# A change to a kernel

A Trainium2 kernel in raw Bass. Each change is traced through the code before it is run; then its result is given, and at the end why.

## The inputs

From the reference program:

~~~python
kernel_name = 'mk_adaln_d1_jaxref_r4_9c84b6'
~~~

The reference program's inputs, by name, type and shape:

~~~text
L0_attn_X: float32 [4, 512, 512]
L0_attn_W_in: float32 [1536, 512]
L0_attn_b_in: float32 [1536]
L0_attn_W_out: float32 [512, 512]
L0_attn_b_out: float32 [512]
L0_ffn_gate_w: float32 [64, 512]
L0_ffn_gu_w: float32 [64, 256, 512]
L0_ffn_dp_w: float32 [64, 512, 128]
L0_ffn_sh_gate_w: float32 [128, 512]
L0_ffn_sh_up_w: float32 [128, 512]
L0_ffn_sh_down_w: float32 [512, 128]
L0_ffn_sh_gate1_w: float32 [1, 512]
L0_c: float32 [4, 512]
L0_wmod: float32 [512, 3072]
~~~

## The kernel

This version passes the check below. Parts that the changes do not touch are left out, as marked.

~~~python
from contextlib import ExitStack
import numpy as np
import concourse.bass as bass
from concourse import mybir
ALU = mybir.AluOpType
ACT = mybir.ActivationFunctionType
F32 = mybir.dt.float32
BF16 = mybir.dt.bfloat16
I32 = mybir.dt.int32
U32 = mybir.dt.uint32
P = 128
BATCH = 4
SEQ = 512
D = 512
KC = D // P
TPB = SEQ // P
TOKENS = BATCH * SEQ
TILES = TOKENS // P
ROT = D // 2
HALF = ROT // 2
EXPERTS = 64
TOPK = 8
# ... lines 23 to 26 left out
WSLOTS = 4
SLOT_COLS = TOKENS // P
PAIRS = TOKENS * TOPK
XW = D + EXPERTS
EXPERT_TILES = TOKENS * TOPK // P + EXPERTS
PLAN = EXPERT_TILES + 8
ROUND = 8
AHEAD = 7
YBUFS = 4
ROUNDS = EXPERT_TILES // ROUND
assert AHEAD <= ROUND == PLAN - EXPERT_TILES
DUMMY_COL = EV * SLOT_COLS
BACK = 5
EARLY = 2
LATE = TOPK - EARLY
# ... lines 42 to 49 left out
    def __init__(self, sem, start=0):
        self.sem, self.start, self.n = sem, start, 0
# ... lines 52 to 55 left out
def build(nc, x_in, w_in, b_col, b_row, w_out, b_out, gates, experts, c_t, w_mod, tables, rope_rows,
# ... lines 57 to 63 left out
    with ctx:
        def sb(name, shape, dt=F32):
            return ctx.enter_context(nc.sbuf_tensor(name, shape, dt))
        def sem(name):
            return ctx.enter_context(nc.semaphore(name))
        x = sb("x", [P, TILES * D])
        front = sb("front", [P, KC * NMOD * D])
# ... lines 71 to 104 left out
        pair = sb("pair", [P, TILES, TOPK], I32)
# ... lines 106 to 112 left out
        mean_var = sb("mean_var", [P, TILES, 2])
        rstd = sb("rstd", [P, TILES])
        shift = sb("shift", [P, TILES])
        std = sb("std", [P, TILES])
# ... lines 117 to 126 left out
        topv = sb("topv", [P, TPB, TOPK])
# ... lines 128 to 137 left out
        gate_sh = sb("gate_sh", [P, TILES])
# ... lines 139 to 141 left out
        ktop = sb("ktop", [P, TILES, TOPK])
        spot = sb("spot", [P, TPB, TOPK], I32)
        spot_p = sb("spot_p", [P, TPB, TOPK], I32)
        spot_c = sb("spot_c", [P, TPB, TOPK], I32)
        place = [sb(f"place{i}", [P, TPB, TOPK], I32) for i in range(2)]
# ... lines 147 to 152 left out
        cum = sb("cum", [EV, 1])
        past = sb("past", [EV, PLAN])
        plan_f = sb("plan_f", [1, 2, PLAN])
        plan = sb("plan", [1, 2, PLAN], I32)
        cum_i = sb("cum_i", [1, EV], I32)
        rounds_f = sb("rounds_f", [1, 1])
        rounds_i = sb("rounds_i", [1, 1], I32)
        xg = [front[:, i * XW:(i + 1) * XW] for i in range(ROUND)]
        gid = sb("gid", [P, ROUND], I32)
        sid = sb("sid", [P, ROUND], I32)
        wgt = sb("wgt", [P, ROUND])
        xT = [h2T[:, i, :].rearrange("p (k t) -> p k t", k=KC) for i in range(4)]
        act, inter, iT = ([region[5][:, (2 * j + i) * P:(2 * j + i + 1) * P] for i in range(2)] for j in range(3))
        yb = [region[4][:, i * D:(i + 1) * D] for i in range(YBUFS)]
        back_at = [((0, 1, 2), (9, 10, 11)), ((3, 4, 5), (12, 13, 14)), ((6, 7, 8), (23, 24, 25)),
                   ((16, 17, 18), (26, 27, 28)), ((20, 21, 22), (29, 30, 31))]
        back_half = [[(wqkv if h[0] >= 20 else front)[:, (h[0] % 20) * D:(h[0] % 20 + LATE // 2) * D]
                      .rearrange("p (k d) -> p k d", k=LATE // 2) for h in halves] for halves in back_at]
        back = [[half[:, k, :] for half in halves for k in range(LATE // 2)] for halves in back_half]
        early = ([wo[:, i, :] for i in range(4)] + [xn[:, i, :] for i in range(4)] + [h2[:, i, :] for i in range(4)]
                 + [rows_a[:, i, :] for i in range(3)] + [rows_b[:, i, :] for i in range(2)] + [bias_kv[:, i, :] for i in range(2)]
                 + [r[:, 2 * i:2 * i + 2, :].rearrange("p a c -> p (a c)") for r in (kcos, ksin) for i in range(2)]
                 + [qcos[:, :], qsin[:, :], shared_act[:, :], shared_inter[:, :]]
                 + [shared_w[:, i * D:(i + 1) * D] for i in range(3)] + [region[5][:, i * D:(i + 1) * D] for i in (2, 3)])
        early = [early[k * TILES:(k + 1) * TILES] for k in range(EARLY)]
        assert all(len(e) == TILES for e in early)
        modr = [h2[0:BATCH, 0:3, :], h2T[0:BATCH, 0:3, :]]
        bout_r = h2[0:BATCH, 3, :]
        first = [h2T[0:BATCH, 3, :], shared_inter[0:BATCH, :]]
        mod_t = [shared_w[0:BATCH, i * D:(i + 1) * D] for i in range(3)]
        bank = [ctx.enter_context(nc.psum_tensor(f"bank{i}", [P, 512], F32)) for i in range(8)]
        mod_bank = [bank[m][0:BATCH, :] for m in (0, 1, 4, 6, 7, 0)]
        s_const = sem("s_const")
        s_cT = sem("s_cT")
        s_small = sem("s_small")
        s_wmod_part = [sem(f"s_wmod0_{k}") for k in range(KC)]
        s_wmod = [sem(f"s_wmod{i}") for i in range(NMOD)]
        s_x0 = sem("s_x0")
        s_x1 = sem("s_x1")
        s_xrest = sem("s_xrest")
        s_win = [sem("s_win_q"), sem("s_win_k"), sem("s_win_v")]
        s_att = sem("s_att")
        s_late = sem("s_late")
        s_modw = sem("s_modw")
        s_rows_a = sem("s_rows_a")
        s_rows_b = sem("s_rows_b")
        s_rows_g = sem("s_rows_g")
        s_prefill = sem("s_prefill")
        s_h2w = sem("s_h2w")
# ... lines 202 to 207 stand in the diff
        s_mod = sem("s_mod")
        s_modv = sem("s_modv")
        s_modT = sem("s_modT")
        s_modr = sem("s_modr")
        s_first = sem("s_first")
        s_cst = sem("s_cst")
        s_v = sem("s_v")
        s_vl = sem("s_vl")
        s_va = sem("s_va")
        s_vb = sem("s_vb")
        s_vq = sem("s_vq")
        s_vc = sem("s_vc")
        s_vd = sem("s_vd")
        s_mv = sem("s_mv")
        s_xn = sem("s_xn")
        s_pres = sem("s_pres")
        s_res = sem("s_res")
        s_tpA = sem("s_tpA")
        s_hT = sem("s_hT")
        s_kv = sem("s_kv")
        s_kvr = sem("s_kvr")
        s_kro = sem("s_kro")
        s_ksq = sem("s_ksq")
        s_kvp = sem("s_kvp")
        s_rn = sem("s_rn")
        s_q = sem("s_q")
        s_qT = sem("s_qT")
        s_qro = sem("s_qro")
        s_as = sem("s_as")
        s_ar = sem("s_ar")
        s_arow = sem("s_arow")
        s_woa = sem("s_woa")
        s_o = sem("s_o")
        s_or = sem("s_or")
        s_mv2 = sem("s_mv2")
        s_xn2 = sem("s_xn2")
        s_h2m = sem("s_h2m")
        s_shw = sem("s_shw")
        s_shg = sem("s_shg")
        s_shs = sem("s_shs")
        s_shi = sem("s_shi")
        s_shd = sem("s_shd")
        s_sht = sem("s_sht")
        s_shx = sem("s_shx")
        s_h2 = sem("s_h2")
        s_tpC = sem("s_tpC")
        s_h2T = sem("s_h2T")
        s_g = sem("s_g")
        s_gate = sem("s_gate")
# ... lines 257 to 274 left out
        s_gid = sem("s_gid")
# ... lines 276 to 296 left out
        x_tiles = x[:, :].rearrange("p (g d) -> p g d", g=TILES)
        h2_view = h2_rows[:, 0:D].rearrange("(b i p) d -> b p i d", i=TPB, p=P)
        w_view = h2_rows[:, D:XW].rearrange("(b i p) e -> b p i e", i=TPB, p=P)
        y_view = y_rows[:, :].rearrange("(g p k) d -> g p k d", p=P, k=TOPK)
# ... lines 301 to 307 left out
        LAST = BATCH - 1
        KEPT, HELD = 1, 2
        h2T_of = {0: h2T, KEPT: hT, HELD: h2T, LAST: xn}
        gate_banks = {0: 2, KEPT: 2, HELD: 4, LAST: 0}
        down_banks = {0: (2, 3, 2, 3), KEPT: (2, 3, 6, 7), HELD: (4, 5, 2, 3), LAST: (0, 1, 6, 7)}
        act_of = {0: shared_act[:, :], KEPT: shared_act[:, :], HELD: kv[:, 0, :], LAST: kv[:, 1, :]}
        inter_of = {0: shared_inter[:, :], KEPT: shared_inter[:, :], HELD: kv[:, 2, :], LAST: kv[:, 3, :]}
# ... lines 315 to 326 left out
        def _(sp):
# ... lines 328 to 349 left out
                for m in range(3):
                    sp.dma_start(rows_a[:, m, :], mod_row(m, b)).then_inc(s_rows_a, 16)
            def load_rows_b(b):
                for m in range(2):
                    sp.dma_start(rows_b[:, m, :], mod_row(3 + m, b)).then_inc(s_rows_b, 16)
            def store_rows(half):
                sp.wait_ge(s_modr, half + 1)
                sp.dma_start(mod_rows[:, :].rearrange("b (m d) -> b m d", m=NMOD)[:, 3 * half:3 * half + 3, :],
                             modr[half]).then_inc(s_modw, 16)
                sp.wait_ge(s_modw, 16 * (half + 1))
            store_rows(0)
            load_rows_a(0)
            sp.dma_start(x_tiles[:, TPB:2 * TPB, :], x_view[1]).then_inc(s_x1, 16)
            for m in range(3, NMOD):
                load_wmod(m)
            for b in range(2, BATCH):
                sp.dma_start(x_tiles[:, b * TPB:(b + 1) * TPB, :], x_view[b]).then_inc(s_xrest, 16)
            store_rows(1)
            load_rows_b(0)
            for b in range(BATCH):
                sp.dma_start(rows_g[:, b, :], mod_row(5, b)).then_inc(s_rows_g, 16)
            sp.dma_start(shared_w[:, :], experts[0]).then_inc(s_shw, 16)
            sp.wait_ge(s_fill, 3)
            sp.dma_start(slots[:, :].rearrange("(p c) w -> p (c w)", p=P), tbl[:, 0:EXPERTS * SLOT_COLS]).then_inc(s_prefill, 16)
            def next_rows_a(b):
                sp.wait_ge(s_woa, KC * b)
                sp.wait_ge(s_res, TPB * b)
                load_rows_a(b)
            next_rows_a(1)
            for b in range(BATCH):
                if b == KEPT:
                    sp.wait_ge(s_h2T, KC * (KEPT + 1))
                    sp.dma_start(h2t_kept[:, :], h2T[:, :, :].rearrange("p c s -> p (c s)")).then_inc(s_kept, 16)
                if b == LAST:
                    sp.wait_ge(s_q, KC * BATCH)
                    sp.wait_ge(s_kept, 16)
                    sp.dma_start(hT.rearrange("p c s -> p (c s)"), h2t_kept[:, :]).then_inc(s_again, 16)
                if b + 2 < BATCH:
                    next_rows_a(b + 2)
                sp.wait_ge(s_h2, TPB * (b + 1))
                sp.dma_start(h2_view[b], h2[:, :, :]).then_inc(s_h2w, 16)
                sp.wait_ge(s_wt, b + 1)
                sp.dma_start(w_view[b], wtok[:, :, :]).then_inc(s_ww, 16)
                if b + 1 < BATCH:
                    load_rows_b(b + 1)
            def load_w(e):
                slot = (e & (WSLOTS - 1)) * WROW
                sp.dma_start(wqkv[:, bass.ds(slot, WROW)], experts[bass.ds(e, 1)].rearrange("o p w -> (o p) w")).then_inc(s_w, 16)
            for e in range(1, WSLOTS + 1):
# ... lines 399 to 406 stand in the diff
                             slots[:, :].rearrange("(p c) w -> p (c w)", p=P)[:, i * n:(i + 1) * n]).then_inc(s_tbl[i], 16)
            sp.wait_ge(s_plan, 2)
            def next_w(e):
                done = sp.value_load(cum_i[0:1, bass.ds(e - WSLOTS, 1)], min_val=1, max_val=EXPERT_TILES)
                sp.wait_ge(s_d, done)
                apart(sp)
                sp.wait_ge(s_w, 16 * e - 16)
                apart(sp)
                load_w(e)
            def all_landed(e):
                tiles = sp.value_load(cum_i[0:1, e:e + 1], min_val=e, max_val=EXPERT_TILES)
                for j, landed in enumerate(s_sc):
                    sp.wait_ge(landed, ((tiles + (YBUFS - 1 - j)) >> (YBUFS.bit_length() - 1)) * 16)
                    apart(sp)
            def read_early(k, groups):
                all_landed(EXPERTS - (TOPK - 1 - k))
                for g in groups:
                    sp.dma_start(early[k][g], y_view[g, :, TOPK - 1 - k, :]).then_inc(s_early[k], 16)
            def read_back(g, h):
                sp.dma_start(back_half[g % BACK][h], y_view[g, :, h * LATE // 2:(h + 1) * LATE // 2, :]).then_inc(s_fl[g % BACK][h], 16)
            with sp.Fori(WSLOTS + 1, EXPERTS - 3) as e:
                next_w(e)
            for e in range(EXPERTS - 3, EV):
                next_w(e)
                n = e - (EXPERTS - 3)
                read_early(n // 2, range(TILES // 2 * (n % 2), TILES // 2 * (n % 2 + 1)))
            all_landed(EXPERTS - LATE // 2)
            for g in range(3):
                read_back(g, 1)
            for g in range(3, BACK):
                done = sp.value_load(cum_i[0:1, EXPERTS - BACK + g:EXPERTS - BACK + g + 1], min_val=1, max_val=EXPERT_TILES)
                sp.wait_ge(s_d, done)
                apart(sp)
                read_back(g, 1)
            sp.wait_ge(s_w, 16 * EXPERTS)
            used = rounds_used(sp)
            for landed in s_sc:
                sp.wait_ge(landed, used * (16 * ROUND // YBUFS))
            apart(sp)
            for g in range(BACK):
                read_back(g, 0)
            for g in range(TILES):
                sp.wait_ge(s_fo, g + 1)
                if g + BACK < TILES:
                    for h in range(2):
                        read_back(g + BACK, h)
                sp.dma_start(out_view[:, g:g + 1, :], x_tiles[:, g:g + 1, :]).then_inc(s_out, 16)
            sp.wait_ge(s_out, 16 * TILES)
        @block.gpsimd
        def _(pool):
            pool.iota(tbl[:, :], pattern=[[0, DUMMY_COL + 1]], base=PAIRS, channel_multiplier=0).then_inc(s_fill, 1)
            pool.iota(pair[:, :, :], pattern=[[P * TOPK, TILES], [1, TOPK]], base=0, channel_multiplier=TOPK).then_inc(s_fill, 1)
            pool.iota(first_row[:, :], pattern=[[TOKENS, EXPERTS]], base=0, channel_multiplier=0).then_inc(s_fill, 1)
            def scatter(b, first, last):
                pool.wait_ge(s_place, b + 1)
                for n in range(first, last):
                    i, k = n // TOPK, n % TOPK
                    if b == LAST and n == HT * TOPK:
# ... lines 465 to 471 stand in the diff
            pool.wait_ge(s_fill, 3)
            for b in range(BATCH - 1):
# ... lines 474 to 480 stand in the diff
            pool.wait_ge(s_ww, 16 * BATCH)
            pool.wait_ge(s_o, TPB * BATCH)
            pool.wait_ge(s_shg, KEPT + 1)
            def gather(t, s):
                if not (isinstance(t, int) and t < ROUND):
                    pool.wait_ge(s_T, t - ROUND + 1)
                    pool.wait_ge(s_wgt, t - ROUND + 1)
                apart(pool)
                pool.indirect_dma_start(
                    out=xg[s], out_offset=None, in_=h2_rows[:, :],
                    in_offset=bass.IndirectOffsetOnAxis(ap=gid[:, s:s + 1], axis=0),
                    bounds_check=TOKENS - 1, oob_is_err=False).then_inc(s_xg[s], 16)
            def put_rows(t, s):
                pool.wait_ge(s_sid, t + 1)
                pool.wait_ge(s_y, t + 1)
                apart(pool)
                pool.indirect_dma_start(
                    out=y_rows[:, :], out_offset=bass.IndirectOffsetOnAxis(ap=sid[:, s:s + 1], axis=0),
                    in_=yb[s % YBUFS], in_offset=None, bounds_check=PAIRS - 1,
                    oob_is_err=False).then_inc(s_sc[s % YBUFS], 16)
            for n in range(AHEAD):
                pool.wait_ge(s_gid, n + 1)
                gather(n, n)
# ... lines 504 to 512 stand in the diff
                with pool.If(r < used):
                    round_pool(r)
            for n in range(AHEAD):
                pool.wait_ge(s_xg[n], used * 16 + 16)
        @block.scalar
        def _(sc):
            sc.wait_ge(s_cT, 16)
            sc.activation(silu_c[:, :], cT[:, :], ACT.Silu).then_inc(s_silu, 1)
            def norm1(b):
                sc.wait_ge(s_mv, b + 1)
                if b:
                    sc.wait_ge(s_tpA, KC * b)
                    sc.wait_ge(s_res, TPB * b)
                for i in range(TPB):
                    sc.activation(xn[:, i, :], x_at(b * TPB + i), ACT.Identity, bias=shift[:, b * TPB + i:b * TPB + i + 1],
                                  scale=rstd[:, b * TPB + i:b * TPB + i + 1]).then_inc(s_xn, 1)
            def turned_h(b, part=range(KC)):
                sc.wait_ge(s_modv, 1)
                if b:
                    sc.wait_ge(s_q, KC * b)
                for c in part:
                    sc.wait_ge(s_tpA, KC * b + c + 1)
                    at = c * BATCH + b
                    sc.activation(hT[:, c, :], bank[c % 2 if b else FIRST_TURN[c]][:, :], ACT.Identity, bias=firstc[:, at:at + 1],
                                  scale=firstc[:, KC * BATCH + at:KC * BATCH + at + 1]).then_inc(s_hT, 1)
            def key_norms(b, tiles=range(TPB)):
                for i in tiles:
                    sc.wait_ge(s_kro, TPB * b + i + 1)
                    if i == 0 and b:
                        sc.wait_ge(s_rn, b)
                    if i == 0 and b == 2:
                        sc.wait_ge(s_shi, 1)
                    if i or b:
                        sc.wait_ge(s_ksq, TPB * b + i)
                    sc.activation(square_junk, kb, ACT.Square, accum_out=ksq[:, i:i + 1]).then_inc(s_ksq, 1)
            def take_q(b, part=range(KC)):
                if b:
                    sc.wait_ge(s_o, TPB * b)
                else:
                    sc.wait_ge(s_small, 32)
                for c in part:
                    sc.wait_ge(s_q, KC * b + c + 1)
                    sc.activation(qT[:, c, :], bank[4 + c % 2][:, :], ACT.Identity,
                                  bias=bqc[:, c:c + 1]).then_inc(s_qT, 1)
            def norm2(b):
                if b:
                    sc.wait_ge(s_h2w, 16 * b)
                sc.wait_ge(s_mv2, b + 1)
                for i in range(TPB):
                    sc.activation(h2[:, i, :], x_at(b * TPB + i), ACT.Identity, bias=shift2[:, i:i + 1],
                                  scale=rstd2[:, i:i + 1]).then_inc(s_xn2, 1)
            def turned_h2(b, part=range(KC)):
                if b == HELD:
                    sc.wait_ge(s_kept, 16)
                elif b:
                    sc.wait_ge(s_shg, b)
                else:
                    sc.wait_ge(s_modw, 32)
                for c in part:
                    sc.wait_ge(s_tpC, KC * b + c + 1)
                    at = c * BATCH + b
                    sc.activation(h2T[:, c, :], bank[c % 2][:, :], ACT.Identity, scale=secondc[:, at:at + 1],
                                  bias=secondc[:, KC * BATCH + at:KC * BATCH + at + 1]).then_inc(s_h2T, 1)
            def norm2_half(b, j):
                if j == 0:
                    sc.wait_ge(s_h2w, 16 * b)
                sc.wait_ge(s_mv2, b + 1 + j)
                for i in range(HT * j, HT * j + HT):
                    sc.activation(h2[:, i, :], x_at(b * TPB + i), ACT.Identity, bias=shift2[:, i:i + 1],
                                  scale=rstd2[:, i:i + 1]).then_inc(s_xn2, 1)
            def turned_h2_half(b, j):
                sc.wait_ge(s_res, TPB * BATCH)
                for c in range(KC):
                    sc.wait_ge(s_tpC, KC * b + 2 * j + c // 2 + 1)
                    at = c * BATCH + b
                    sc.activation(xn[:, c, HT * P * j:HT * P * (j + 1)],
                                  bank[c // 2][:, HT * P * (c % 2):HT * P * (c % 2 + 1)], ACT.Identity,
                                  scale=secondc[:, at:at + 1],
                                  bias=secondc[:, KC * BATCH + at:KC * BATCH + at + 1]).then_inc(s_h2T, 1)
            def exponents(b):
                if b:
                    sc.wait_ge(s_wt, b)
                sc.wait_ge(s_top, b + 1)
                for i in range(TPB):
                    sc.activation(etop[:, i, :], logit[:, i, 1:EV], ACT.Exp, bias=ntop[:, i:i + 1]).then_inc(s_ex, 1)
                if b:
                    sc.wait_ge(s_gate, b)
                sc.activation(esh[:, :], logit[:, :, 0], ACT.Exp, scale=-1.0).then_inc(s_ex, 1)
            def shared_silu(b):
                sc.wait_ge(s_shg, b + 1)
                if b == KEPT:
                    sc.wait_ge(s_shi, 1)
                sc.wait_ge(s_ksq, TPB * (2 if b == 0 else BATCH))
                sc.activation(act_of[b], bank[gate_banks[b]][:, :], ACT.Silu).then_inc(s_shs, 1)
# ... lines 607 to 614 stand in the diff
                    norm2(b)
                    key_norms(b + 1, range(0, 1))
                    turned_h2(b, range(0, 2))
                    key_norms(b + 1, range(1, 2))
# ... lines 619 to 625 stand in the diff
                    norm2_half(b, 1)
# ... lines 627 to 633 stand in the diff
                if b + 2 < BATCH:
                    turned_h(b + 2, range(2, KC))
            for b in range(1, BATCH):
                shared_silu(b)
            def take_x(t, s):
                sc.wait_ge(s_T, t + 1)
                if not (isinstance(t, int) and t < 4):
                    sc.wait_ge(s_G, t - 3)
                sc.activation(h2T[:, s % 4, :], bank[s % 2][:, :], ACT.Copy).then_inc(s_xT, 1)
            def silu(t, s):
                sc.wait_ge(s_G, t + 1)
                if not (isinstance(t, int) and t < 2):
                    sc.wait_ge(s_in, t - 1)
                sc.activation(act[s % 2], bank[2 + s % 2][:, 0:INNER], ACT.Silu).then_inc(s_sl, 1)
            def own_pairs(t, r, s):
                col = sc.value_load(plan[0:1, 0, bass.ds(t, 1)], min_val=0, max_val=DUMMY_COL)
                if not (isinstance(t, int) and t < ROUND):
                    sc.wait_ge(s_in, t - ROUND + 1)
                    sc.wait_ge(s_sc[s % YBUFS], 16 * (ROUND // YBUFS) * r + 16 * (s // YBUFS - 1))
                e = ((col >> (SLOT_COLS.bit_length() - 1)) + (EXPERTS - 1)) & (EXPERTS - 1)
                sc.activation(wgt[:, s:s + 1], xg[s][:, bass.ds(e + D, 1)], ACT.Copy).then_inc(s_wgt, 1)
                sc.activation(sid[:, s:s + 1], tbl[:, bass.ds(col, 1)], ACT.Copy).then_inc(s_sid, 1)
            def round_act(r):
                for s in range(ROUND):
                    take_x(r * ROUND + s + 2, s + 2)
                    own_pairs(r * ROUND + s, r, s)
                    silu(r * ROUND + s, s)
            take_x(0, 0)
            take_x(1, 1)
            sc.wait_ge(s_plan, 2)
            for i in range(4):
                sc.wait_ge(s_tbl[i], 16)
            round_act(0)
            used = rounds_used(sc)
            with sc.Fori(1, ROUNDS) as r:
                with sc.If(r < used):
                    round_act(r)
        @block.vector
        def _(ve):
            def step(t, ins):
                ve.wait_ge(t.sem, t.mark(ins))
            t0 = Tally(s_v)
            ve.memset(ones_bf[:, :], 1.0).then_inc(s_cst, 1)
            ve.memset(ones1[:, :], 1.0).then_inc(s_cst, 1)
            ve.memset(mask[:, :, 0:1], 1.0).then_inc(s_cst, 1)
            ve.memset(seen[:, TPB, :], 0.0).then_inc(s_cst, 1)
            def one_over_root(t, n, to, last, cols=slice(0, TPB)):
                step(t, ve.tensor_scalar(to.bitcast(I32), var[:, n, cols].bitcast(I32), 1, 0x7fffffff,
                                         ALU.logical_shift_right, ALU.bitwise_xor))
                step(t, ve.tensor_scalar(to, to, ROOT_GUESS, None, ALU.mult))
                for i in range(3):
                    step(t, ve.scalar_tensor_tensor(out=corr[:, n, cols], in0=to, scalar=-0.5, in1=to, op0=ALU.mult, op1=ALU.mult))
                    step(t, ve.tensor_tensor(corr[:, n, cols], corr[:, n, cols], var[:, n, cols], ALU.mult))
                    done = ve.scalar_tensor_tensor(out=to, in0=corr[:, n, cols], scalar=1.5, in1=to, op0=ALU.add, op1=ALU.mult)
                    if last is None or i < 2:
                        step(t, done)
                    else:
                        done.then_inc(last, 1)
            def stats1(b):
                t = Tally(s_vl, (2 * TPB + 13) * b)
                at = slice(b * TPB, (b + 1) * TPB)
                if b:
                    ve.wait_ge(s_mv, b)
                for i in range(TPB):
                    a = t.mark(ve.bn_stats(stats[:, i, :], x_at(b * TPB + i)))
                for i in range(TPB):
                    ve.wait_ge(s_vl, a - TPB + 1 + i)
                    apart(ve)
                    c = t.mark(ve.bn_aggr(mean_var[:, b * TPB + i, :], stats[:, i, :]))
                ve.wait_ge(s_vl, c)
                step(t, ve.tensor_scalar(var[:, 0, :], mean_var[:, at, 1], LN_EPS, None, ALU.add))
                one_over_root(t, 0, rstd[:, at], None)
                step(t, ve.tensor_tensor(std[:, at], var[:, 0, :], rstd[:, at], ALU.mult))
                ve.scalar_tensor_tensor(out=shift[:, at], in0=mean_var[:, at, 0], scalar=-1.0, in1=rstd[:, at],
                                        op0=ALU.mult, op1=ALU.mult).then_inc(s_mv, 1)
# ... lines 709 to 721 left out
            stats1(0)
# ... lines 723 to 796 left out
            def weigh_w_out(b):
                t = Tally(s_vq, VQ * b + VQ - 1)
                ve.wait_ge(s_as, b + 1)
                ve.wait_ge(s_rows_a, 48 * (b + 1))
                if b:
                    ve.wait_ge(s_woa, KC * b)
                step(t, ve.tensor_copy(asum[:, :], bank[6][:, 0:KC]))
                if b:
                    ve.wait_ge(s_o, TPB * b)
                for k in range(KC):
                    ve.scalar_tensor_tensor(out=woa[:, k, :], in0=wo[:, k, :], scalar=asum[:, k:k + 1],
                                            in1=rows_a[:, 0, :], op0=ALU.mult, op1=ALU.mult).then_inc(s_woa, 1)
# ... lines 809 to 814 left out
            def places(b):
# ... lines 816 to 829 left out
                if b >= 2:
                    ve.wait_ge(s_scat[b % 2], 16 * TOPK * TPB * (b // 2))
# ... lines 832 to 895 left out
            def places_half(b, j, t):
                at = slice(HT * j, HT * j + HT)
                ve.wait_ge(s_rk, TPB * b + HT * (j + 1))
                if j == 0:
                    ve.wait_ge(s_scat[b % 2], 16 * TOPK * TPB * (b // 2))
# ... lines 901 to 915 left out
                t = Tally(s_vc, VC * b)
                if b:
                    ve.wait_ge(s_rk, TPB * b)
                    ve.wait_ge(s_ex, (TPB + 1) * b)
                    ve.wait_ge(s_wt, b)
                step(t, ve.tensor_copy(seen[:, 0, :], seen[:, TPB, :]))
                ve.wait_ge(s_g, TPB * (b + 1))
                step(t, ve.tensor_copy(logit[:, :, :].rearrange("p i e -> p (i e)"), bank[7][:, 0:TPB * EV]))
                apart(ve)
                for i in range(TPB):
                    c = t.mark(ve.max(topv[:, i, :], logit[:, i, 1:EV]))
                ve.wait_ge(s_vc, c)
                ve.tensor_scalar(ntop[:, :], topv[:, :, 0], -1.0, None, ALU.mult).then_inc(s_top, 1)
                for i in range(TPB):
                    t.mark(ve.match_replace(replaced[:, i, :], topv[:, i, :], logit[:, i, 1:EV], NEG))
                ve.wait_ge(s_vc, t.start + t.n)
                step(t, ve.tensor_tensor(mask[:, :, 1:EV], replaced[:, :, :], logit[:, :, 1:EV], ALU.not_equal))
                for i in range(TPB):
                    step(t, ve.tensor_tensor(seen[:, i + 1, :], seen[:, i, :], mask[:, i, :], ALU.add))
                    ve.nop().then_inc(s_mask, 1)
                assert t.n == VC, t.n
            def shared_inner(b):
                ve.wait_ge(s_shs, b + 1)
                if b == KEPT:
                    ve.wait_ge(s_shd, TPB)
                ve.tensor_tensor(inter_of[b], bank[gate_banks[b] + 1][:, :], act_of[b], ALU.mult).then_inc(s_shi, 1)
            def shared_sum(b, tiles=range(TPB)):
                ve.wait_ge(s_rows_g, 16 * BATCH)
                for i in tiles:
                    g = b * TPB + i
                    ve.wait_ge(s_shd, g + 1)
                    if g:
                        ve.wait_ge(s_shx, g)
                    ve.scalar_tensor_tensor(out=shared_out, in0=bank[down_banks[b][i]][:, :], scalar=gate_sh[:, g:g + 1],
                                            in1=rows_g[:, b, :], op0=ALU.mult, op1=ALU.mult).then_inc(s_sht, 1)
                    ve.wait_ge(s_sht, g + 1)
                    ve.tensor_tensor(x_at(g), x_at(g), shared_out, ALU.add).then_inc(s_shx, 1)
            ve.wait_ge(s_att, 16 * 3)
            keys_values(0)
            key_roots(0)
            residual(0)
            ve.wait_ge(s_x1, 16)
            stats1(1)
            away_from_zero(5, modr[1][:, 2, :])
            t0.mark(ve.tensor_scalar(modr[1][:, 0, :], mod_bank[4], 1.0, None, ALU.add))
            step(t0, ve.tensor_copy(modr[1][:, 1, :], mod_bank[3]))
            ve.nop().then_inc(s_modr, 1)
            ve.wait_ge(s_late, 16 * 4)
            rope_queries(0)
# ... lines 965 to 973 stand in the diff
                        add_x(b, i)
                        if b == 1:
                            shared_sum(0, range(i, i + 1))
                        if i + 1 < TPB:
                            residual(b + 1, range(i, i + 1))
# ... lines 979 to 986 stand in the diff
                    keys_values(b + 1, range(3, 4))
                    key_roots(b + 1)
                    weights(b)
                    rope_queries(b + 1)
                    take_sums(b + 1)
                    finish_h2(ve, b, range(0, HT))
                    weigh_w_out(b + 1)
                    finish_h2(ve, b, range(HT, TPB))
                    if b == 0:
                        shared_inner(0)
                else:
                    tb, tc, td = Tally(s_vb, VB * b), Tally(s_vc, VC * b), Tally(s_vd, VD * b)
                    add_x(b, 0, tb)
                    add_x(b, 1, tb)
                    roots2_half(b, 0, tb)
                    add_x(b, 2, tb)
                    add_x(b, 3, tb)
                    roots2_half(b, 1, tb)
                    for j in range(2):
                        choose_half(b, j, tc)
                        places_half(b, j, td)
                    finish_h2(ve, b)
                    weights(b)
                    ve.wait_ge(s_cnt, 1)
                    step(t0, ve.tensor_copy(count_i[:, :], bank[6][0:EV, 0:1]))
                    step(t0, ve.tensor_scalar(count_f[:, :], count_i[:, :], float(P - 1), None, ALU.add))
                    step(t0, ve.tensor_copy(count_i[:, :], count_f[:, :]))
                    step(t0, ve.tensor_scalar(tiles_i[:, :], count_i[:, :], 7, None, ALU.logical_shift_right))
                    step(t0, ve.tensor_copy(tiles_f[:, :], tiles_i[:, :]))
                    step(t0, ve.tensor_scalar(tiles_f[:, :], tiles_f[:, :], 1.0, None, ALU.max))
                    step(t0, ve.memset(tiles_f[0:1, :], 0.0))
                    step(t0, ve.tensor_scalar(col_step[:, :], tiles_f[:, :], -1.0, float(SLOT_COLS), ALU.mult, ALU.add))
                    ve.tensor_copy(tiles_f[:, :], tiles_f[:, :]).then_inc(s_ntile, 1)
                    ve.wait_ge(s_cum, 1)
                    step(t0, ve.tensor_copy(cum[:, :], bank[6][0:EV, 1:2]))
                    t0.mark(ve.tensor_copy(cum_i[:, :], bank[6][0:1, 8:8 + EV]))
                    step(t0, ve.tensor_scalar(rounds_f[:, :], bank[6][0:1, 8 + EV - 1:8 + EV], -1.0, None, ALU.add))
                    step(t0, ve.tensor_copy(rounds_i[:, :], rounds_f[:, :]))
                    step(t0, ve.tensor_scalar(rounds_i[:, :], rounds_i[:, :], ROUND.bit_length() - 1, None, ALU.logical_shift_right))
                    ve.tensor_scalar(past[:, :], const[0:EV, C_FLAT:C_FLAT + PLAN], cum[:, 0:1], None, ALU.is_ge).then_inc(s_past, 1)
                    shared_inner(KEPT)
                    ve.wait_ge(s_flat, 1)
                    t0.mark(ve.tensor_tensor(plan_f[:, 0, :], bank[7][0:1, 0:PLAN], const[0:1, C_FLAT:C_FLAT + PLAN], ALU.add))
                    step(t0, ve.tensor_scalar(plan_f[:, 1, :], bank[7][0:1, 256:256 + PLAN], float(EV - 1), None, ALU.min))
                    step(t0, ve.tensor_scalar(plan_f[:, 0, :], plan_f[:, 0, :], float(DUMMY_COL), None, ALU.min))
                    ve.tensor_copy(plan[:, 0, :], plan_f[:, 0, :]).then_inc(s_plan, 1)
                    ve.tensor_copy(plan[:, 1, :], plan_f[:, 1, :]).then_inc(s_plan, 1)
                    shared_inner(HELD)
                    shared_sum(KEPT)
                    shared_inner(LAST)
                    shared_sum(HELD)
            def tokens(t, n):
                col = ve.value_load(plan[0:1, 0, bass.ds(t, 1)], min_val=0, max_val=DUMMY_COL)
                if not (isinstance(t, int) and t < ROUND):
                    ve.wait_ge(s_T, t - ROUND + 1)
                ve.tensor_scalar(gid[:, n:n + 1], tbl[:, bass.ds(col, 1)], TOPK.bit_length() - 1, None,
                                 ALU.logical_shift_right).then_inc(s_gid, 1)
            def gated(t, s):
                ve.wait_ge(s_wgt, t + 1)
                ve.wait_ge(s_sl, t + 1)
                if not (isinstance(t, int) and t < 2):
                    ve.wait_ge(s_I, t - 1)
                ve.scalar_tensor_tensor(out=inter[s % 2], in0=bank[2 + s % 2][:, INNER:GU],
                                        scalar=wgt[:, s:s + 1], in1=act[s % 2],
                                        op0=ALU.mult, op1=ALU.mult).then_inc(s_in, 1)
            def take_y(t, r, s):
                ve.wait_ge(s_d, t + 1)
                if not (isinstance(t, int) and t < YBUFS):
                    ve.wait_ge(s_sc[s % YBUFS], 16 * (ROUND // YBUFS) * r + 16 * (s // YBUFS))
                ve.tensor_copy(yb[s % YBUFS], bank[4 + s % 2][:, :]).then_inc(s_y, 1)
            def take_inter(t, s):
                ve.wait_ge(s_I, t + 1)
                if not (isinstance(t, int) and t < 2):
                    ve.wait_ge(s_d, t - 1)
                ve.tensor_copy(iT[s % 2], bank[6 + s % 2][:, 0:P]).then_inc(s_iT, 1)
            def round_ve(r):
                for s in range(ROUND):
                    t = r * ROUND + s
                    tokens(t + AHEAD, (s + AHEAD) % ROUND)
                    if not (isinstance(t, int) and t < 1):
                        take_inter(t - 1, (s - 1) % 2)
                    gated(t, s)
                    if not (isinstance(t, int) and t < 2):
# ... lines 1070 to 1079 stand in the diff
                with ve.If(r < used):
                    round_ve(r)
            take_inter(used * ROUND - 1, ROUND - 1)
            take_y(used * ROUND - 2, used - 1, ROUND - 2)
            take_y(used * ROUND - 1, used - 1, ROUND - 1)
            for k in range(EARLY):
                ve.wait_ge(s_early[k], 16 * TILES)
            for g in range(TILES):
                ve.tensor_tensor(early[0][g], early[0][g], early[1][g], ALU.add).then_inc(s_esum, 1)
            tf = Tally(s_fm)
            for g in range(TILES):
                part = back[g % BACK]
                ve.wait_ge(s_fl[g % BACK][1], 16 * (g // BACK + 1))
                step(tf, ve.tensor_tensor(part[4], part[4], part[5], ALU.add))
                ve.wait_ge(s_esum, g + 1)
                step(tf, ve.tensor_tensor(part[4], part[4], early[0][g], ALU.add))
                ve.wait_ge(s_ft, g + 1)
                step(tf, ve.tensor_tensor(part[4], part[4], bank[g % BACK][:, :], ALU.add))
                step(tf, ve.tensor_tensor(part[4], part[4], rows_g[:, g // TPB, :], ALU.mult))
                ve.tensor_tensor(x_at(g), x_at(g), part[4], ALU.add).then_inc(s_fo, 1)
        @block.tensor
        def _(pe):
            pe.wait_ge(s_silu, 1)
            def modulate(m):
                if m:
                    pe.wait_ge(s_wmod[m], 16)
                for k in range(KC):
                    if m == 0:
                        pe.wait_ge(s_wmod_part[k], 16)
                    mm = pe.matmul(mod_bank[m], silu_c[:, k * BATCH:(k + 1) * BATCH], wmod[m][:, k, :],
                                   start=(k == 0), stop=(k == KC - 1))
                mm.then_inc(s_mod, 1)
            modulate(0)
            modulate(1)
            pe.wait_ge(s_const, 16)
            for c in range(KC):
                for i in range(TPB):
                    if c == 0:
                        pe.wait_ge(s_xn, i + 1)
                    mm = pe.transpose(bank[FIRST_TURN[c]][:, i * P:(i + 1) * P], xn[:, i, c * P:(c + 1) * P], ident)
                mm.then_inc(s_tpA, 1)
            pe.wait_ge(s_first, 1)
            for m in range(2):
                for c in range(KC):
                    at = (m * KC + c) * BATCH
                    mm = pe.transpose(bank[2][:, at:at + BATCH], first[m][:, c * P:(c + 1) * P], ident[0:BATCH, 0:BATCH])
            mm.then_inc(s_modT, 1)
            modulate(2)
            def turn_h(b, part=range(KC)):
                for c in part:
# ... lines 1130 to 1230 left out
            def shared_gate_up(b, halves=range(2)):
# ... lines 1232 to 1234 left out
                if b == LAST:
# ... lines 1236 to 1248 left out
            def shared_down(b, tiles=range(TPB)):
                pe.wait_ge(s_shi, b + 1)
                for i in tiles:
# ... lines 1252 to 1257 left out
                    if b == LAST and i >= 2:
# ... lines 1259 to 1292 left out
            for b in range(BATCH):
# ... lines 1294 to 1299 left out
                if b == LAST:
# ... lines 1301 to 1338 left out
            shared_gate_up(LAST)
            shared_down(HELD)
            shared_down(LAST)
# ... lines 1342 to 1392 left out
            pe.wait_ge(s_shx, TILES)
# ... lines 1394 to 1404 left out
            for g in range(TILES):
# ... lines 1406 to 1428 left out
    order = np.concatenate([np.arange(0, ROT, 2), np.arange(1, ROT, 2), np.arange(ROT, D)])
# ... lines 1430 to 1460 left out
~~~

## The check

Each version is built for the chip and then run in the instruction-level simulator with its race detector on. The run must end, and the outputs must be finite and agree with the reference within bounds. A version can fail by a data race, a semaphore race, a deadlock, NaN or inf, wrong values, a read of memory that it has not written, or a refusal by the build. The simulator fills memory that was never written with NaN and refuses most reads of bytes that still belong to an earlier tile. The race detector takes semaphore waits and drains, with what follows from them, as order. Queue order serves between TensorE's matmuls and transposes, except in the row-tile case below; on another engine it does not order a compute instruction's write after an earlier compute instruction's read, whatever the distance. It also counts as data races, when nothing orders them, two engines on one PSUM bank and 32-partition quadrant, reads included; two matmuls from different row tiles of one tiling mode into one bank and quadrant; and two Pool instructions in which different Q7 cores both read or both write the same 16 partitions, the cores being counted from each operand's start partition. A wait on an engine's compute instruction covers its earlier compute instructions. Most reads of SBUF or PSUM bytes last written under another tensor's name are refused, padding included.

## Change 1, to the kernel above

~~~diff
--- before.py
+++ after.py
@@ -202,6 +202,7 @@
         s_kept = sem("s_kept")
         s_again = sem("s_again")
         s_scat = [sem("s_scat0"), sem("s_scat1")]
+        s_scat_last = [sem("s_scat_last0"), sem("s_scat_last1")]
         s_tbl = [sem(f"s_tbl{i}") for i in range(4)]
         s_fill = sem("s_fill")
         s_silu = sem("s_silu")
@@ -399,8 +400,10 @@
                 if e > 1:
                     sp.wait_ge(s_w, 16 * (e - 1))
                 load_w(e)
-            for done in s_scat:
-                sp.wait_ge(done, 16 * TOPK * TILES // 2)
+            sp.wait_ge(s_scat[0], 16 * TOPK * TPB * 2)
+            sp.wait_ge(s_scat[1], 16 * TOPK * TPB)
+            for done in s_scat_last:
+                sp.wait_ge(done, 16 * TOPK * TPB // 2)
             for i in range(4):
                 n = EXPERTS * SLOT_COLS // 4
                 sp.dma_start(tbl[:, SLOT_COLS + i * n:SLOT_COLS + (i + 1) * n],
@@ -465,7 +468,8 @@
                         pool.wait_ge(s_place, b + 2)
                     pool.indirect_dma_start(
                         out=slots[:, :], out_offset=bass.IndirectOffsetOnAxis(ap=place[b % 2][:, i, k:k + 1], axis=0),
-                        in_=pair[:, b * TPB + i, k:k + 1], in_offset=None).then_inc(s_scat[b % 2], 16)
+                        in_=pair[:, b * TPB + i, k:k + 1], in_offset=None).then_inc(
+                            s_scat[b % 2] if b < LAST else s_scat_last[n // 4 % 2], 16)
             def landed(b, n):
                 pool.wait_ge(s_scat[b % 2], 16 * (TOPK * TPB * (b // 2) + n))
             pool.wait_ge(s_prefill, 16)
@@ -474,7 +478,10 @@
                 for n in range(0, TOPK * TPB, TOPK):
                     scatter(b, n, n + TOPK)
                     landed(b, n + TOPK)
-            scatter(LAST, 0, TOPK * TPB)
+            for n in range(0, TOPK * TPB, 4):
+                if n >= 8:
+                    pool.wait_ge(s_scat_last[n // 4 % 2], 64 * (n // 8))
+                scatter(LAST, n, n + 4)
             pool.wait_ge(s_tbl[0], 16)
             pool.wait_ge(s_plan, 2)
             pool.wait_ge(s_h2w, 16 * BATCH)
@@ -504,9 +511,9 @@
             def round_pool(r):
                 for s in range(ROUND):
                     n = s + AHEAD
+                    put_rows(r * ROUND + s, s)
                     pool.wait_ge(s_gid, r * ROUND + n + 1)
                     gather(r * ROUND + n, n % ROUND)
-                    put_rows(r * ROUND + s, s)
             round_pool(0)
             used = rounds_used(pool)
             with pool.Fori(1, ROUNDS) as r:
@@ -607,8 +614,9 @@
             norm1(0)
             turned_h(0)
             key_norms(0)
-            take_q(0)
+            take_q(0, range(0, 3))
             norm1(1)
+            take_q(0, range(3, KC))
             turned_h(1)
             for b in range(BATCH):
                 if b + 1 < BATCH:
@@ -619,7 +627,10 @@
                     turned_h2(b, range(2, KC))
                     exponents(b)
                     key_norms(b + 1, range(2, TPB))
-                    take_q(b + 1)
+                    take_q(b + 1, range(0, 3))
+                    if b + 2 < BATCH:
+                        norm1(b + 2)
+                    take_q(b + 1, range(3, KC))
                 else:
                     norm2_half(b, 0)
                     turned_h2_half(b, 0)
@@ -627,7 +638,6 @@
                     turned_h2_half(b, 1)
                     exponents(b)
                 if b + 2 < BATCH:
-                    norm1(b + 2)
                     turned_h(b + 2, range(0, 2))
                 if b == 0:
                     shared_silu(0)
@@ -965,9 +975,8 @@
             take_sums(0)
             ve.wait_ge(s_modT, 2)
             ve.tensor_copy(secondc[:, :], bank[0][:, 0:2 * KC * BATCH]).then_inc(s_modv, 1)
+            weigh_w_out(0)
             ve.wait_ge(s_xrest, 16 * (BATCH - 2))
-            stats1(2)
-            weigh_w_out(0)
             for b in range(BATCH):
                 if b + 1 < BATCH:
                     for i in range(TPB):
@@ -979,8 +988,8 @@
                     roots2(b)
                     keys_values(b + 1, range(0, 2))
                     residual(b + 1, range(TPB - 1, TPB))
-                    if b == 0:
-                        stats1(LAST)
+                    if b + 2 < BATCH:
+                        stats1(b + 2)
                     choose(b)
                     keys_values(b + 1, range(2, 3))
                     places(b)
@@ -1070,10 +1079,11 @@
                         take_y(t - 2, r if s >= 2 else r - 1, (s - 2) % ROUND)
             shared_sum(BATCH - 1)
             ve.wait_ge(s_plan, 2)
-            for i in range(4):
-                ve.wait_ge(s_tbl[i], 16)
+            ve.wait_ge(s_tbl[0], 16)
             for n in range(AHEAD):
                 tokens(n, n)
+            for i in range(1, 4):
+                ve.wait_ge(s_tbl[i], 16)
             round_ve(0)
             used = rounds_used(ve)
             with ve.Fori(1, ROUNDS) as r:
~~~

### Trace

1. The hunks, in order.
- H1 adds two semaphores `s_scat_last`.
- H2 changes the sync-queue waits ahead of the four `tbl` loads.
- H3 sends the increments of batch LAST's scatters to `s_scat_last[n // 4 % 2]`.
- H4 issues the LAST scatters in groups of 4, with waits on `s_scat_last`.
- H5 moves `put_rows` ahead of `gather` in `round_pool`; it touches `xg`, `yb`, `s_gid`, `s_sid`, `s_y`, `s_T`.
- H6 and H7 split `take_q` into chunks 0..2 and 3 and move `norm1(b + 2)` between them; they touch `qT`, banks 4 and 5, `xn`, `s_mv`, `s_tpA`, `s_res`.
- H8 removes the later `norm1(b + 2)`.
- H9 drops `stats1(2)` from the prologue and puts `weigh_w_out(0)` ahead of the `s_xrest` wait.
- H10 runs `stats1(b + 2)` inside trips b = 0 and 1.
- H11 leaves only `s_tbl[0]` ahead of `tokens(0..6)` on VectorE.

2. Scatter counts (H1 to H4). TOPK * TPB = 32 DMAs per batch. `s_scat[0]` receives batches 0 and 2, 64 DMAs, 1024 = `16 * TOPK * TPB * 2`. `s_scat[1]` now receives batch 1 only, 512 = `16 * TOPK * TPB`. Batch 3 has groups n = 0, 4, ..., 28, with parity 0,1,0,1,0,1,0,1. Each semaphore gets 4 groups of 64, total 256 = `16 * TOPK * TPB // 2`. All totals match.
Can an intermediate wait be met by the wrong increments? At n = 8 the wait is 64 on semaphore 0, and only group 0 has been issued there. At n = 12 it is 64 on semaphore 1 (group 4 only). At n = 16 and 20 it is 128, at n = 24 and 28 it is 192. Each wait equals the full count of everything issued on that semaphore, and the next group is issued behind it. The Trainium skill, "DMA: Bandwidth & Descriptors", warns that a shared semaphore can be filled by a later DMA's early completions. No later DMA is in flight on the waited semaphore here.
`places_half` for b = 3 waits `s_scat[1] >= 512`, still batch 1's total. The repeated `wait_ge(s_place, b + 1)` is harmless, and `n == HT * TOPK` is still hit inside a group.

3. H5, possible cycle. At t = r*8 + s, Pool now waits `s_y >= t + 1` before `gather(t + 7)`. `s_y` reaches t+1 through `take_y(t)`, which VectorE issues in its trip t+2, after `tokens(t + 9)`, `take_inter(t + 1)` and `gated(t + 2)`.
- `tokens(t + 9)` waits `s_T >= t + 2`, which needs gather t+1.
- `gated(t + 2)` needs `s_wgt`, `s_sl >= t + 3`. ScalarE reaches `silu(t + 2)` after `take_x(t + 4)`, which waits `s_T >= t + 5` and so needs gather t+4.
- `own_pairs(t + 2)` waits on the scatter of tile t-6, and `take_y(t)` on that of tile t-4.
Before `put_rows(t)`, Pool has issued gathers up to t+6 and puts up to t-1. For t = 0 these are the prologue gathers 0..6. The visible demand is t+4. The TensorE round is left out, so its lookahead cannot be counted. For the last tile, T = used*8 - 1, `take_y(T)` comes from the epilogue, and `gather(T + 7)` then needs `s_gid >= T + 8`, given in trip T. The final `s_xg[n]` waits keep their counts. The printed lines show no cycle.

4. H6 to H10, ScalarE and VectorE order. `stats1` still runs 0, 1, 2, 3 in order, so `Tally(s_vl, 21 * b)` and `wait_ge(s_mv, b)` hold: 4 + 4 + 1 + (2 + 9) + 1 = 21.
`norm1(2)` waits `s_mv >= 3`, `s_tpA >= 8`, `s_res >= 8`. `stats1(2)` and `residual(1, 3)` stand in VectorE trip 0 before `choose(0)`, while `norm1(2)` stands after `exponents(0)`, which waits for `choose(0)`. Both are therefore satisfied. `s_tpA >= 8` was already passed in `turned_h(1)`.
VectorE's `rope_queries(1)`, which needs `qT`, comes later than both producers. `norm1(3)` in trip 1 has the same shape, with `stats1(3)` ahead of `choose(1)`.
In the prologue `norm1(1)` needs `stats1(1)` and `residual(0)`, both issued before `rope_queries(0)`. `wait_ge(s_xrest, 32)` still precedes `stats1(2)`. `weigh_w_out(0)` reads `wo`, `rows_a` and bank 6 behind its own waits and the earlier `s_late` wait, and touches no x tile. These hunks close.

5. H11, which `tbl` columns `tokens(0..6)` reads. SLOT_COLS = 16 and n = 64 * 16 / 4 = 256. Load i writes columns 16 + 256i to 272 + 256i, so load 0 holds experts 1..16. The column comes from `plan[0, 0, t]`.
`tiles_f` is `max(tiles, 1.0)` for every expert, and `memset(tiles_f[0:1, :], 0.0)` zeroes entry 0. Tile t therefore belongs to an expert e <= t + 1 <= 7, and `col_step = 16 - tiles` puts its column in 16e..16e+15, at most 127. The matmul that forms the plan is left out. `own_pairs` decodes the expert as `col >> 4`, which agrees with this layout.
The bytes actually read lie inside load 0, covered by `ve.wait_ge(s_tbl[0], 16)`. The declared range is `max_val=DUMMY_COL`, wider than load 0. The Trainium skill does not say whether the detector tracks the resolved column or the whole range. The first later read, `tokens(7, 7)` in `round_ve(0)`, stands behind all four waits.

6. H11, what else the removed waits ordered. Loads 1..3 write `tbl` columns 272..1039. Earlier accesses to those bytes are the iota and the prefill DMA, ordered on the sync queue through `s_fill` and the scatter semaphores, since Pool waits `s_prefill` before any scatter. ScalarE keeps all four `s_tbl` waits. Pool does not read `tbl`. Each `s_tbl[i]` has one DMA and a wait at 16.

7. H2 and H5, ordering by implication. The four loads read `slots` only after all 128 scatters have been counted in step 2. `gather(t)` overwrites `xg[t % 8]` behind `s_T` and `s_wgt >= t - 7`, unchanged. `tokens(t, n)` rewrites `gid[:, n]` behind `s_T >= t - 7`, which follows the landing of gather t-8. `put_rows` keeps its `s_sid` and `s_y` waits. On the first Pool `s_place` wait nothing moved, and batch 3 writes `place[1]` behind batch 1's 512.

8. `xn` and PSUM under H7. `norm1(b + 2)` writes `xn` earlier than before by one `take_q` chunk, and its readers (the transposes, `residual`) are covered by `s_tpA` and `s_res`. It touches no PSUM bank. `take_q` chunk 3 reads bank 5 behind `s_q >= KC*b + 4`. Delaying it only delays TensorE instructions that wait on `s_qT`. Whether TensorE places a wait on `s_xn` ahead of the q matmul of chunk 3 is in lines left out. `norm1` now comes earlier, which only helps that case.

9. Weighing. No certain fault was found. The counts of the new semaphores are exact, and the reordered waits form no visible cycle. The riskiest new access is `tokens(0..6)` reading `tbl[:, bass.ds(col, 1)]` while loads 1..3 may be in flight. It is closed by `ve.wait_ge(s_tbl[0], 16)` together with the `ALU.max` at 1.0, which keeps the column at or below 127. Next in risk is a deadlock from H5 if the unseen TensorE lookahead exceeds t+6. The forecast is a pass.

Verdict before the run: it passes the check (chance of passing: 77 in 100).

### Result

The version failed with a data race.

~~~text
RaceCondition: Single-core race (core 0)
WRITE(front) without proper synchronization with prior op WRITE(front) that updates s_xg6 to 336, but this WRITE only waited on s_xg6 >= 320. Both are SDMA packets (numbered per (queue, engine) ring, over the whole run, in the order their producers registered them): prior is packets on SWDGE queue 0 (qPoolDynamic) engines 0,1,2,3,4,5,6,7,8,9,10,11,12,13,14,15 (#454 on engine 0); current is packets on HWDGE queue of SP (qSPDynamicHW) engines 0,1,2,3,4,5,6,7,8,9,10,11,12,13,14,15 (#172 on engine 0): different DMA queues, and nothing but a waited semaphore orders packets across queues. Remedy: wa [cut]
Prior Instruction I-1313 :  PL DMACopy out=[dt.float32@front_set+3456:[[12288, 128], [1, 576]]] in=[dt.float32@h2_rows_set:[[576, 2048], [1, 576]], dt.int32@gid_set+6:[[8, 128], [1, 1]], R[Pool_val_2047_1311]] queue=qPoolDynamic mode=Copy oob_is_err=False cce_op=AluOpType.bypass single_packet=False ant_dge_precooked=False  update:S[s_xg6]+=16
Current Instruction I-529 :  SP DMACopy out=[dt.float32@front_set+3072:[[12288, 128], [1, 1536]]] in=[dt.float32@y_rows_set+1048576:[[4096, 128], [1, 1536]]] queue=qSPDynamicHW mode=Copy oob_is_err=True cce_op=AluOpType.bypass single_packet=False ant_dge_precooked=True  update:S[s_fl2a]+=16
~~~

## Trying a fix

The prior write, I-1313, is the Pool gather into `xg[6]`, `front` elements 3456 to 4031, raising `s_xg6` to 336. The current write, I-529, is `read_back(2, 0)` into 3072 to 4607; SP's order reaches only `s_xg6` 320. The message's remedy is cut. One prologue gather and one per round make 336 the 21st, so `used` is 20 and this is the unused `gather(T + 7)`, T being the last tile. Formerly `put_rows(T)` followed it on Pool's queue, so SP's full `s_sc` counts covered it. H5's moved `put_rows` line puts it behind. Gathers to T+6 still precede `put_rows(T)`; the `read_back(g, 1)` and early destinations lie outside `xg`. SP must wait for that landing; a wait there keeps H5's order.

~~~diff
--- before.py
+++ after.py
@@ -447,4 +447,6 @@
                 sp.wait_ge(landed, used * (16 * ROUND // YBUFS))
             apart(sp)
+            sp.wait_ge(s_xg[AHEAD - 1], used * 16 + 16)
+            apart(sp)
             for g in range(BACK):
                 read_back(g, 0)
~~~

`used * 16 + 16` is the final total of `s_xg[6]`, 336 here, so SP cannot issue `read_back(g, 0)` before the last gather has landed, and no later increment can meet the wait. Pool's end already waits for the same value. That gather needs nothing from the read-backs, so no cycle arises. The remaining risks are a later race that this one hid and the added register wait on SP; both look small. Chance of passing: 88 in 100.

The patched version passed the check.

The run confirms that a wait for the last slot-6 gather removes the reported race; the patched version was not run on a chip. The patch cures it and keeps H5's order. It holds all five `read_back(g, 0)`, though only g = 2 reaches `xg[6]`; a wait ahead of that one, not run here, would order the same pair. That the early destinations and the halves in `wqkv` lie outside `xg` rests partly on left-out lines. No run tested a hunk alone.

## Why change 1 failed

The Trainium skill, "DMA: Bandwidth & Descriptors", gives the deciding rule: each engine's semaphore increment lands only after that engine's earlier writes, and on SWDGE all 16 engines post one. A full `s_sc` count therefore covers gathers issued earlier on Pool's queue, and none issued later.

On a chip (not run) the two writes are unordered too. Tile 166 is likely a dummy with index `PAIRS >> 3` = 2048, past `bounds_check`.

The trace in hindsight. Step 3 tested H5 only for a cycle and passed over the tail with "The final `s_xg[n]` waits keep their counts." Those waits hold Pool alone. For the gather, step 7 checked only what precedes it: "`gather(t)` overwrites `xg[t % 8]` behind `s_T` and `s_wgt >= t - 7`, unchanged." It did not ask who uses those bytes afterwards under another name. Step 1 listed neither `front` nor `s_sc` for H5.

The printed code was enough to see it: `xg` and part of `back_half`, `read_back(2, 0)`'s destination included, are views of `front`, and `read_back(g, 0)` stands behind `sp.wait_ge(landed, used * (16 * ROUND // YBUFS))` with no `s_xg` wait. Writing out Pool's last trip in the new order gives put 159 and then gather 166.

The scatter totals of step 2 and the column bound of step 5 recount correctly. The early `tbl` read ranked first in step 9 also stands in the patched version, which passed the simulator.

To carry over. When two DMAs on one queue swap order in a loop, run the last trip and find which DMA is now issued after the last one whose semaphore another engine waits on. Then check every alias of its destination for a later reader or writer, and of its source for a later writer, that relied on that wait.
